# A change to a kernel

A Trainium2 kernel in raw Bass. Each change is traced through the code before it is run; then its result is given, and at the end why.

## The inputs

From the reference program:

~~~python
kernel_name = 'mk_decoder_preln_d4_seqx_r8_66ca7a'
~~~

The reference program's inputs, by name, type and shape:

~~~text
x: float32 [1, 1024, 128]
ctx_1024: float32 [1, 6404, 128]
mask_SxS_bc0: bool [1024, 1024]
mask_BxSxS2_if1: int32 [1, 1024, 6404]
mask_BxS2_bk0: bool [1, 6404]
mask_BxS2_if0: int32 [1, 6404]
L0_attn_Wq: float32 [128, 128]
L0_attn_Wk: float32 [32, 128]
L0_attn_Wv: float32 [32, 128]
L0_attn_Wp: float32 [128, 128]
L0_attn_q_gain: float32 [16]
L0_xattn_Wq: float32 [128, 128]
L0_xattn_Wk: float32 [128, 128]
L0_xattn_Wv: float32 [128, 128]
L0_xattn_hist_W: float32 [128, 256]
L0_xattn_hist_b: float32 [256]
L0_xattn_hist_ln_g: float32 [256]
L0_xattn_hist_ln_b: float32 [256]
L0_xattn_ctx_W1: float32 [256, 64]
L0_xattn_ctx_b1: float32 [64]
L0_xattn_ctx_W2: float32 [64, 1]
L0_xattn_ctx_b2: float32 [1]
L0_xattn_kg_W1: float32 [256, 128]
L0_xattn_kg_b1: float32 [128]
L0_xattn_kg_ln_g: float32 [128]
L0_xattn_kg_ln_b: float32 [128]
L0_xattn_kg_W2: float32 [128, 144]
L0_xattn_kg_b2: float32 [144]
L0_xattn_proj_W: float32 [128, 128]
L0_xattn_proj_b: float32 [128]
L0_ffn_Wg: float32 [128, 8]
L0_ffn_W1: float32 [8, 128, 256]
L0_ffn_W2: float32 [8, 256, 128]
L1_attn_time_decay: float32 [128]
L1_attn_time_first: float32 [128]
L1_attn_time_mix_k: float32 [1, 1, 128]
L1_attn_time_mix_v: float32 [1, 1, 128]
L1_attn_time_mix_r: float32 [1, 1, 128]
L1_attn_W_key: float32 [128, 128]
L1_attn_W_value: float32 [128, 128]
L1_attn_W_receptance: float32 [128, 128]
L1_attn_W_output: float32 [128, 128]
L1_xattn_Wq: float32 [128, 128]
L1_xattn_Wk: float32 [128, 128]
L1_xattn_Wv: float32 [128, 128]
L1_xattn_Wo: float32 [128, 128]
L1_xattn_bo: float32 [128]
L1_ffn_W1: float32 [128, 512]
L1_ffn_b1: float32 [512]
L1_ffn_W2: float32 [512, 128]
L1_ffn_b2: float32 [128]
L2_attn_w_qkv: float32 [384, 128]
L2_attn_w_out: float32 [128, 128]
L2_attn_b_out: float32 [128]
L2_attn_proj: float32 [8, 16, 128]
L2_xattn_q_w: float32 [128, 128]
L2_xattn_q_b: float32 [128]
L2_xattn_kv_w: float32 [128, 256]
L2_xattn_kv_b: float32 [256]
L2_xattn_proj_w: float32 [128, 128]
L2_xattn_proj_b: float32 [128]
L2_ffn_gate_w: bfloat16 [32, 128]
L2_ffn_bias: float32 [32]
L2_ffn_W1: bfloat16 [32, 128, 64]
L2_ffn_W3: bfloat16 [32, 128, 64]
L2_ffn_W2: bfloat16 [32, 64, 128]
L2_ffn_sw1: bfloat16 [64, 128]
L2_ffn_sw3: bfloat16 [64, 128]
L2_ffn_sw2: bfloat16 [128, 64]
L3_attn_Wq: float32 [4, 128, 128]
L3_attn_Wk: float32 [4, 128, 128]
L3_attn_Wv: float32 [4, 128, 128]
L3_attn_Wg: float32 [4, 128, 128]
L3_attn_Wo: float32 [4, 128, 128]
L3_attn_W1: float32 [4, 128, 256]
L3_attn_W2: float32 [4, 256, 128]
L3_attn_ln_scale: float32 [128]
L3_attn_ln_bias: float32 [128]
L3_attn_gn_scale: float32 [4, 128]
L3_attn_gn_bias: float32 [4, 128]
L3_xattn_Wk: float32 [128, 128]
L3_xattn_bk: float32 [128]
L3_xattn_Wv: float32 [128, 128]
L3_xattn_bv: float32 [128]
L3_xattn_Wq: float32 [128, 128]
L3_xattn_bq: float32 [128]
L3_xattn_Woff: float32 [80, 128]
L3_xattn_boff: float32 [80]
L3_xattn_Wo: float32 [128, 128]
L3_xattn_bo: float32 [128]
L3_ffn_W1: float32 [8, 128, 512]
L3_ffn_b1: float32 [8, 512]
L3_ffn_W2: float32 [8, 512, 128]
L3_ffn_b2: float32 [8, 128]
~~~

## The kernel

This version passes the check below. Parts that the changes do not touch are left out, as marked.

~~~python
from contextlib import ExitStack
import concourse.bass as bass
from concourse import mybir
P = 128
T = 1024
NT = T // P
D = 128
H = 16
HD = D // H
S = 6404
KT = (S + P - 1) // P
SP = KT * P
BANK = 512
# ... lines 14 to 28 left out
    def step(self, ins):
        ins.then_inc(self.sem, 1)
        self.n += 1
        self.eng.wait_ge(self.sem, self.base + self.n)
# ... lines 33 to 42 left out
    def sb(self, name, shape, dt=F32):
        return self.ctx.enter_context(self.nc.sbuf_tensor(self.unique(name), shape, dt))
# ... lines 45 to 68 left out
    def sb(self, name, shape, dt=F32):
        return self.ctx.enter_context(self.nc.sbuf_tensor(name, shape, dt))
# ... lines 71 to 75 left out
def setup(k, need):
# ... lines 77 to 81 left out
    with Stage(nc) as s:
# ... lines 83 to 111 left out
        def _(dve):
            nc.vector.memset(k.ones[:], 1.0).then_inc(zeroed, 1)
            dve.wait_ge(loaded, 16 * n_loads)
            nc.vector.tensor_copy(k.ident16[:], k.ident[:]).then_inc(zeroed, 1)
# ... lines 116 to 139 left out
        both = s.sb("both", [P, NT, 2])
# ... lines 141 to 690 left out
            before = g.sb("before", [P, P])
# ... lines 692 to 1060 left out
def cross(k, q, out, mask8=None, maskT=None):
# ... lines 1062 to 1074 left out
    with Stage(nc) as s:
# ... lines 1076 to 1154 left out
        def _(pe):
# ... lines 1156 to 1173 left out
            def queries(e):
# ... lines 1175 to 1177 left out
                for t in range(NT):
                    last = nc.tensor.transpose(ring(e)[:, 0:BANK].bitcast(BF16)[:, t * P:(t + 1) * P],
                                               qstack[:, p % 2, t].rearrange("p a r -> p (a r)"), k.ident16[:])
                last.then_inc(ring_filled, 1)
            def shifted(e):
# ... lines 1183 to 1186 left out
                for m in range(4):
                    last = nc.tensor.transpose(ring(e)[:, 0:BANK].bitcast(BF16)[:, m * P:(m + 1) * P],
                                               qstack[:, p % 2, 4 * b + m].rearrange("p a r -> p (a r)"), k.ident16[:])
# ... lines 1190 to 1382 left out
def mask_turned(k, mask8, maskT):
    nc = k.nc
    groups = [(t, range(a, min(a + 4, KT))) for t in range(NT) for a in range(0, KT, 4)]
    with Stage(nc) as s:
# ... lines 1387 to 1395 left out
        def _(pe):
            for i, (t, cs) in enumerate(groups):
                if i >= NBANK:
                    pe.wait_ge(odd_kept if i % 2 else even_kept, i // 2 - NBANK // 2 + 1)
                for j, c in enumerate(cs):
                    last = nc.tensor.matmul(k.ps[:, i % NBANK, j * P:(j + 1) * P], mask8[:, t, c * P:(c + 1) * P], k.ident16[:],
# ... lines 1402 to 1474 left out
def causal_attend(k, q, keys, values, later, out):
# ... lines 1476 to 1487 left out
    with Stage(nc) as s:
# ... lines 1489 to 1555 left out
        def _(pe):
            def turned(e, stack, first, last):
                for m, t in enumerate(range(first, last)):
                    done = nc.tensor.transpose(ring(e)[:, 0:BANK].bitcast(BF16)[:, m * P:(m + 1) * P],
                                               stack(t).rearrange("p a r -> p (a r)"), k.ident16[:])
# ... lines 1561 to 2581 left out
LAYERS, RH, RW, RF = 4, 8, 16, 256
# ... lines 2583 to 2588 left out
def last_tallies():
    by_pe, by_act, by_dve = Tally(), Tally(), Tally()
    for kind, n in last_steps():
        if kind == "chain":
            by_dve.add("var", n)
            by_act.add("dev", n)
            for i in range(LAYERS):
# ... lines 2596 to 2636 left out
def hash_gates(k, gate):
    nc = k.nc
    with Stage(nc) as g:
        a = g.sb("a", [P, NT])
        b = g.sb("b", [P, NT])
        c = g.sb("c", [P, NT])
        sign = g.sb("sign", [P, NT])
        eq = g.sb("eq", [P, NT, HASHED])
        order = g.sem("order")
        block = g.block()
        @block.vector
        def _(dve):
            o = InOrder(dve, order)
            o.step(nc.vector.tensor_tensor(a[:], k.h[:, :, 0], k.h[:, :, 1], ALU.add))
            o.step(nc.vector.tensor_scalar(sign[:], a[:], 0.0, None, ALU.is_ge))
            o.step(nc.vector.tensor_scalar(sign[:], sign[:], 2.0, -1.0, ALU.mult, ALU.add))
            o.step(nc.vector.tensor_tensor(a[:], a[:], sign[:], ALU.mult))
            floor(o, nc, b, a, c)
            o.step(nc.vector.tensor_tensor(a[:], b[:], sign[:], ALU.mult))
            for first in (True, False):
                o.step(nc.vector.tensor_scalar(sign[:], a[:], 1.0 / HASHED, None, ALU.mult))
                floor(o, nc, b, sign, c)
                o.step(nc.vector.scalar_tensor_tensor(out=a[:], in0=b[:], scalar=-float(HASHED), in1=a[:], op0=ALU.mult, op1=ALU.add))
                if first:
                    o.step(nc.vector.tensor_tensor(gate[:], mid(k.iota[:, 0:HASHED], NT), bc(a[:], [P, NT, HASHED]), ALU.is_equal))
                    o.step(nc.vector.tensor_scalar(a[:], a[:], 1.0, None, ALU.add))
            o.step(nc.vector.tensor_tensor(eq[:], mid(k.iota[:, 0:HASHED], NT), bc(a[:], [P, NT, HASHED]), ALU.is_equal))
            o.step(nc.vector.tensor_tensor(gate[:], gate[:], eq[:], ALU.add))
            o.step(nc.vector.tensor_scalar(gate[:], gate[:], 0.5, None, ALU.mult))
def layers_and_samples(k, hash_loads):
    nc, dr = k.nc, k.dram
    n = "L3_xattn_"
    full, rest = S // P, S % P
    W = CHUNK * P
    by_pe, by_act, by_dve = last_tallies()
    steps = last_steps()
    lines_of = k.table_dram.rearrange("r (h c) -> (r h) c", h=H)
    with Stage(nc) as s:
        table = s.sb("table", [P, 2, NT, 8])
        within = s.sb("within", [P, RH * P])
        powers_in = s.sb("powers_in", [P, 2 * RH])
        blocks = s.sb("blocks", [P, P + 1])
        grow = s.sb("grow", [P, P])
        head_of = s.sb("head_of", [P, RH])
        ln = s.sb("ln", [P, 2])
        raw = s.sb("raw", [P, LAYERS, 4, D])
        wo = s.sb("wo", [P, LAYERS, D])
        gn = s.sb("gn", [P, 2, LAYERS, D])
        w1 = s.sb("w1", [P, LAYERS, RF])
        w2 = s.sb("w2", [P, LAYERS, RF // P, D])
        bq = s.sb("bq", [P, D])
        bq_col = s.sb("bq_col", [P, 1])
        bo = s.sb("bo", [P, D])
        boff = s.sb("boff", [P, HN])
        where = s.sb("where", [P, NT, HN])
        head_row = s.sb("head_row", [P, HN])
        mask = s.sb("mask", [P, KT], I32)
        loads = [(table[:], dr["c_rot16"]), (within[:], dr["c_within"].rearrange("p h n -> p (h n)")),
                 (powers_in[:], dr["c_powers"].rearrange("p j h -> p (j h)")),
                 (blocks[:], dr["c_blocks"]), (grow[:], dr["c_grow"]), (head_of[:], dr["c_head_of"]),
                 (ln[:, 0:1], dr["L3_attn_ln_scale"].rearrange("(p a) -> p a", a=1)),
                 (ln[:, 1:2], dr["L3_attn_ln_bias"].rearrange("(p a) -> p a", a=1)),
                 (wo[:], dr["L3_attn_Wo"].rearrange("l p d -> p l d")),
                 (gn[:, 0], dr["L3_attn_gn_scale"].partition_broadcast(P)),
                 (gn[:, 1], dr["L3_attn_gn_bias"].partition_broadcast(P)),
                 (w1[:], dr["L3_attn_W1"].rearrange("l p f -> p l f")),
                 (bq[:], row(k, n + "bq", D)), (bq_col[:], dr[n + "bq"].rearrange("(p a) -> p a", a=1)),
                 (bo[:], row(k, n + "bo", D)), (boff[:], row(k, n + "boff", HN)),
                 (where[:], dr["c_where"]), (head_row[:], dr["c_head_row"]),
                 (mask[:, 0:full], dr["mask_BxS2_if0"][0, 0:full * P].rearrange("(t p) -> p t", p=P))]
        loads += hash_loads
        loads += [(w2[:, i], dr["L3_attn_W2"][i].rearrange("(c p) d -> p c d", p=P)) for i in range(LAYERS)]
        loads += [(raw[:, :, j, :], dr["L3_attn_W" + m].rearrange("l p d -> p l d")) for j, m in enumerate("qkvg")]
        ends = (mask[0:rest, full:full + 1], dr["mask_BxS2_if0"][0, full * P:S].rearrange("(p a) -> p a", a=1))
        loaded = s.sem("loaded")
        deformable_lines(k, loads, (mask[:, full:full + 1], dr["c_one32"]), ends, loaded)
        n_loads = 16 * (len(loads) + 2)
        mean_v = s.sb("mean_v", [P, LAYERS * RH])
        turn_c = s.sb("turn_c", [P, NT, RW])
        turn_s = s.sb("turn_s", [P, NT, 2, RW // 2])
# ... lines 2717 to 2722 stand in the diff
        stats = s.sb("stats", [P, CHUNK, 6])
        both = s.sb("both", [P, CHUNK, 2])
        var = s.sb("var", [P, CHUNK])
        dev = s.sb("dev", [P, CHUNK])
        inv = s.sb("inv", [P, CHUNK])
        t1 = s.sb("t1", [P, CHUNK, 2 * D])
        t2 = s.sb("t2", [P, CHUNK, 2 * D])
        rot = s.sb("rot", [P, CHUNK, 2 * D])
        rin = s.sb("rin", [P, CHUNK, D])
        vs = s.sb("vs", [P, CHUNK, D])
        silu = s.sb("silu", [P, CHUNK, D])
        kqT = k.hT[:, 0:2 * W]
        qv = s.sb("qv", [P, 2, W])
        kvm = s.sb("kvm", [P, CHUNK, D])
        state = s.sb("state", [P, LAYERS, CHUNK + 1, D])
        scale = hb
        lift = s.sb("lift", [P, CHUNK, D])
        prod = s.sb("prod", [P, CHUNK, RH * P])
        y = s.sb("y", [P, CHUNK, D])
        sq = kvm
        red = s.sb("red", [P, CHUNK * RH])
        dev_h = s.sb("dev_h", [P, CHUNK * RH])
        yT = s.sb("yT", [P, W])
        hid = t1[:].rearrange("p t n -> p (t n)")
        qpT = s.sb("qpT", [P, W])
        qp = k.h
        room = t2[:].rearrange("p t n -> p (t n)")
        pos, a, b = (room[:, j * CHUNK * HN:(j + 1) * CHUNK * HN].rearrange("p (t m) -> p t m", t=CHUNK) for j in range(3))
        c_ = rot[:].rearrange("p t n -> p (t n)")[:, 0:CHUNK * HN].rearrange("p (t m) -> p t m", t=CHUNK)
        index = s.sb("index", [P, NT, HN], U32)
        frac = s.sb("frac", [P, 2, NT, HN])
        line = s.sb("line", [P, 4, HN, LINE])
        room = prod[:].rearrange("p t n -> p (t n)")
        near = room[:, 0:HN * 2 * HD].rearrange("p (m d) -> p m d", m=HN)
        far = room[:, HN * 2 * HD:2 * HN * 2 * HD].rearrange("p (m d) -> p m d", m=HN)
        weighted = room[:, 2 * HN * 2 * HD:HN * 5 * HD].rearrange("p (m d) -> p m d", m=HN)
        score = s.sb("score", [P, HN])
        top = s.sb("top", [P, H])
        attended = s.sb("attended", [P, D])
        attT = s.sb("attT", [P, P])
        tensor_done = s.sem("tensor_done")
        scalar_done = s.sem("scalar_done")
        vector_done = s.sem("vector_done")
        counted = s.sem("counted")
        spread = s.sem("spread")
        order = s.sem("order")
        gathered = [s.sem(f"gathered{i}") for i in range(4)]
        block = s.block()
        def slot(c, j):
            return (CHUNK * c + j) % (CHUNK + 1)
        def pair(ap):
            return ap.rearrange("p (t n) -> p t n", n=P)
        @block.gpsimd
        def _(pool):
            for t in range(NT):
                if t % CHUNK == 0:
                    pool.wait_ge(vector_done, by_dve("index", t // CHUNK))
                if t >= 4:
                    pool.wait_ge(vector_done, by_dve("used", t - 4))
                for j in range(HN):
                    nc.gpsimd.indirect_dma_start(line[:, t % 4, j, :], None, lines_of,
                                                 bass.IndirectOffsetOnAxis(ap=index[:, t, j:j + 1], axis=0)).then_inc(gathered[t % 4], 16)
        @block.tensor
        def _(pe):
            def turn_tiles(bank, src):
# ... lines 2788 to 2803 stand in the diff
                            last = nc.tensor.transpose(k.ps[:, bank, j * P:(j + 1) * P], rot[:, j, m * D:(m + 1) * D], k.ident[:])
                    last.then_inc(tensor_done, 1)
                    pe.wait_ge(vector_done, by_dve("rin", c, i))
                    pe.wait_ge(scalar_done, by_act("v", c, i))
                    for j in range(CHUNK):
                        last = nc.tensor.matmul(k.ps[:, 7, j * P:(j + 1) * P], rin[:, j, :], vs[:, j, :], start=True, stop=True)
                    last.then_inc(tensor_done, 1)
                    def scores(two):
                        for j in (2 * two, 2 * two + 1):
                            for g in range(4):
                                rows = slice(32 * g, 32 * g + 32)
                                last = nc.tensor.matmul(k.ps[:, g, 2 * P * (j % 2):2 * P * (j % 2 + 1)], kqT[rows, j * P:(j + 1) * P],
                                                        qv[rows, :, j * P:(j + 1) * P], start=True, stop=True)
                        last.then_inc(tensor_done, 1)
                    def weigh(j):
                        acc = k.ps[:, 4, j * P:(j + 1) * P]
                        nc.tensor.matmul(acc, kqT[:, W + j * P:W + (j + 1) * P], state[:, i, slot(c, j), :], start=True, stop=False,
                                         skip_group_check=True)
                        for h in range(RH):
                            last = nc.tensor.matmul(acc[:, h * RW:(h + 1) * RW], prod[:, j, h * P:(h + 1) * P],
                                                    vs[:, j, h * RW:(h + 1) * RW], start=False, stop=True, skip_group_check=True)
                        return last
                    pe.wait_ge(scalar_done, by_act("silu", c, i))
# ... lines 2827 to 2832 stand in the diff
                    weigh(0)
                    pe.wait_ge(vector_done, by_dve("prod1", c, i))
                    scores(1)
                    weigh(1)
                    for j in (2, 3):
# ... lines 2838 to 2855 stand in the diff
                            last = nc.tensor.matmul(k.ps[:, 2, j * P:(j + 1) * P], hid[:, m * W + j * P:m * W + (j + 1) * P], w2[:, i, m, :],
                                                    start=(m == 0), stop=(m == 1))
                    last.then_inc(tensor_done, 1)
                pe.wait_ge(vector_done, by_dve("h3", c))
                turn_tiles(3, hb).then_inc(tensor_done, 1)
                pe.wait_ge(vector_done, by_dve("hT3", c))
                nc.tensor.matmul(k.ps[:, 4, 0:W], k.wT[n + "Wq"][:], hTc[:], start=True, stop=True).then_inc(tensor_done, 1)
                for j in range(CHUNK):
                    last = nc.tensor.matmul(k.ps[:, 1, j * P:(j + 1) * P], hTc[:, j * P:(j + 1) * P], k.wT[n + "Wq"][:], start=True, stop=True)
                last.then_inc(tensor_done, 1)
                pe.wait_ge(vector_done, by_dve("qpT", c))
                for j in range(CHUNK):
                    last = nc.tensor.matmul(k.ps[:, 2, j * HN:(j + 1) * HN], qpT[:, j * P:(j + 1) * P], k.wT[n + "Woff"][:], start=True, stop=True)
                last.then_inc(tensor_done, 1)
            def post(t):
                pe.wait_ge(vector_done, by_dve("sampled", t))
                nc.tensor.transpose(k.ps[:, 5, 0:P], attended[:], k.ident[:]).then_inc(tensor_done, 1)
                pe.wait_ge(vector_done, by_dve("sT", t))
                nc.tensor.matmul(k.ps[:, 5, P:2 * P], attT[:], k.wT[n + "Wo"][:], start=True, stop=True).then_inc(tensor_done, 1)
            pe.wait_ge(counted, 1)
            nc.tensor.matmul(k.ps[:, 5, 0:1], k.ones[:], few[:, 0:1], start=True, stop=True).then_inc(spread, 1)
            for kind, m in steps:
                if kind == "chain":
                    chain(m)
                else:
                    post(m)
        @block.scalar
        def _(act):
            def root(dst, src, at):
                act.wait_ge(vector_done, at)
                nc.scalar.activation(dst[:], src[:], ACT.Sqrt).then_inc(scalar_done, 1)
            def chain(c):
                root(dev, var, by_dve("var", c))
                for i in range(LAYERS):
                    root(dev, var, by_dve("var1", c, i))
                    act.wait_ge(tensor_done, by_pe("sides", c, i))
                    sides = k.ps[:, 2:4, :].rearrange("p b (t m d) -> p (b t) m d", t=2, m=2)
                    nc.scalar.copy(vs[:], sides[:, :, 0, :]).then_inc(scalar_done, 1)
                    nc.scalar.activation(silu[:], sides[:, :, 1, :], ACT.Silu).then_inc(scalar_done, 1)
                    act.wait_ge(tensor_done, by_pe("turns", c, i))
                    nc.scalar.copy(kqT[:, 0:W], k.ps[:, 6, :]).then_inc(scalar_done, 1)
                    root(dev_h, red, by_dve("var2", c, i))
                    root(dev, var, by_dve("var3", c, i))
                    act.wait_ge(tensor_done, by_pe("up", c, i))
                    nc.scalar.activation(hid, k.ps[:, 0:2, :].rearrange("p b n -> p (b n)"), ACT.Gelu_apprx_tanh).then_inc(scalar_done, 1)
                root(dev, var, by_dve("var4", c))
            def post(t):
                act.wait_ge(vector_done, by_dve("shifted", t))
                nc.scalar.activation(score[:], score[:], ACT.Exp).then_inc(scalar_done, 1)
            act.wait_ge(loaded, n_loads)
            for kind, m in steps:
                if kind == "chain":
                    chain(m)
                else:
                    post(m)
        @block.vector
        def _(dve):
            o = InOrder(dve, order)
            def centre(src, dst, stats, both, var, dev, inv, at, width):
                for j in range(width):
                    o.step(nc.vector.bn_stats(stats[:, j, :], src[j]))
                    o.step(nc.vector.bn_aggr(both[:, j, :], stats[:, j, :]))
                nc.vector.tensor_scalar(var[:], both[:, :, 1], 1e-5, None, ALU.add).then_inc(vector_done, 1)
                dve.wait_ge(scalar_done, at)
                o.step(nc.vector.reciprocal(inv[:], dev[:]))
                for j in range(width - 1):
                    o.step(nc.vector.tensor_scalar(dst[:, j, :], src[j], both[:, j, 0:1], inv[:, j:j + 1], ALU.subtract, ALU.mult))
                j = width - 1
                return nc.vector.tensor_scalar(dst[:, j, :], src[j], both[:, j, 0:1], inv[:, j:j + 1], ALU.subtract, ALU.mult)
            def heads(ap):
                return ap.rearrange("p t (h d) -> p t h d", d=RW)
            def members(ap, odd):
                return ap.rearrange("p t (h f two) -> p t h f two", two=2, f=RW // 2)[:, :, :, :, odd]
            def grown(c, i, j):
                return nc.vector.scalar_tensor_tensor(out=state[:, i, slot(c, j + 1), :], in0=state[:, i, slot(c, j), :],
                                                      scalar=blocks[:, P:P + 1], in1=kvm[:, j, :], op0=ALU.mult, op1=ALU.add)
            def retention(c, i):
                mine = [X[:, j, :] for j in range(CHUNK)]
                centre(mine, hb, stats, both, var, dev, inv, by_act("dev1", c, i), CHUNK).then_inc(vector_done, 1)
                dve.wait_ge(tensor_done, by_pe("hT1", c, i))
# ... lines 2936 to 2972 left out
                o.step(nc.vector.tensor_copy(y[:], pair(k.ps[:, 4, :])))
                o.step(nc.vector.tensor_tensor(sq[:], y[:], y[:], ALU.mult))
                by_head = y[:].rearrange("p t (h d) -> p (t h) d", d=RW)
                o.step(nc.vector.tensor_reduce(red[:], sq[:].rearrange("p t (h d) -> p (t h) d", d=RW), AX.X, ALU.add))
                nc.vector.tensor_scalar(red[:], red[:], 1.0 / RW, 1e-5, ALU.mult, ALU.add).then_inc(vector_done, 1)
                dve.wait_ge(scalar_done, by_act("dev2", c, i))
                o.step(nc.vector.reciprocal(red[:], dev_h[:]))
                o.step(nc.vector.tensor_tensor(by_head, by_head, bc(red[:], [P, CHUNK * RH, RW]), ALU.mult))
                o.step(nc.vector.tensor_tensor(y[:], y[:], scale[:], ALU.mult))
                nc.vector.tensor_tensor(y[:], y[:], lift[:], ALU.add).then_inc(vector_done, 1)
                dve.wait_ge(tensor_done, by_pe("yT", c, i))
                nc.vector.tensor_copy(yT[:], k.ps[:, 6, :]).then_inc(vector_done, 1)
                dve.wait_ge(tensor_done, by_pe("wo", c, i))
                o.step(nc.vector.tensor_tensor(X[:], X[:], pair(k.ps[:, 7, :]), ALU.add))
                centre(mine, hb, stats, both, var, dev, inv, by_act("dev3", c, i), CHUNK).then_inc(vector_done, 1)
                dve.wait_ge(tensor_done, by_pe("hT2", c, i))
                nc.vector.tensor_scalar(hTc[:], k.ps[:, 3, 0:W], ln[:, 0:1], ln[:, 1:2], ALU.mult, ALU.add).then_inc(vector_done, 1)
                dve.wait_ge(tensor_done, by_pe("down", c, i))
                o.step(nc.vector.tensor_tensor(X[:], X[:], pair(k.ps[:, 2, :]), ALU.add))
            def chain(c):
                ts = slice(CHUNK * c, CHUNK * c + CHUNK)
                outer = [k.x[:, CHUNK * c + j, :] for j in range(CHUNK)]
                o.step(centre(outer, X, stats, both, var, dev, inv, by_act("dev", c), CHUNK))
                for i in range(LAYERS):
                    retention(c, i)
                o.step(nc.vector.tensor_tensor(k.x[:, ts, :], k.x[:, ts, :], X[:], ALU.add))
                centre(outer, hb, stats, both, var, dev, inv, by_act("dev4", c), CHUNK).then_inc(vector_done, 1)
                dve.wait_ge(tensor_done, by_pe("hT3", c))
                nc.vector.tensor_copy(hTc[:], k.ps[:, 3, 0:W]).then_inc(vector_done, 1)
                dve.wait_ge(tensor_done, by_pe("qpT", c))
                nc.vector.tensor_scalar(qpT[:], k.ps[:, 4, 0:W], bq_col[:, 0:1], None, ALU.add).then_inc(vector_done, 1)
                dve.wait_ge(tensor_done, by_pe("qp", c))
                o.step(nc.vector.tensor_tensor(qp[:, ts, :], pair(k.ps[:, 1, 0:W]), mid(bq[:], CHUNK), ALU.add))
                dve.wait_ge(tensor_done, by_pe("off", c))
                o.step(nc.vector.tensor_tensor(pos[:], k.ps[:, 2, 0:CHUNK * HN].rearrange("p (t m) -> p t m", t=CHUNK),
                                               mid(boff[:], CHUNK), ALU.add))
                o.step(nc.vector.tensor_tensor(pos[:], pos[:], where[:, ts, :], ALU.add))
                o.step(nc.vector.tensor_scalar(a[:], pos[:], few[:, 2:3], None, ALU.mult))
                floor(o, nc, b, a, c_)
                o.step(nc.vector.scalar_tensor_tensor(out=pos[:], in0=b[:], scalar=few[:, 3:4], in1=pos[:], op0=ALU.mult, op1=ALU.add))
                o.step(nc.vector.tensor_scalar(a[:], pos[:], few[:, 1:2], 0.0, ALU.mult, ALU.is_lt))
                o.step(nc.vector.scalar_tensor_tensor(out=pos[:], in0=a[:], scalar=few[:, 1:2], in1=pos[:], op0=ALU.mult, op1=ALU.add))
                o.step(nc.vector.tensor_scalar(pos[:], pos[:], 1.0 / (S - 1), 2.0, ALU.mult, ALU.mult))
                o.step(nc.vector.tensor_scalar(pos[:], pos[:], -1.0, 1.0, ALU.add, ALU.add))
                o.step(nc.vector.tensor_scalar(pos[:], pos[:], float(S), -1.0, ALU.mult, ALU.add))
                o.step(nc.vector.tensor_scalar(pos[:], pos[:], 0.5, None, ALU.mult))
                floor(o, nc, b, pos, c_)
                o.step(nc.vector.tensor_tensor(frac[:, 1, ts, :], pos[:], b[:], ALU.subtract))
                o.step(nc.vector.tensor_scalar(b[:], b[:], -2.0, float(S), ALU.max, ALU.min))
                o.step(nc.vector.tensor_scalar(b[:], b[:], 2.0, float(H), ALU.add, ALU.mult))
                o.step(nc.vector.tensor_tensor(b[:], b[:], mid(head_row[:], CHUNK), ALU.add))
                nc.vector.tensor_copy(index[:, ts, :], b[:]).then_inc(vector_done, 1)
                o.step(nc.vector.tensor_scalar(frac[:, 0, ts, :], frac[:, 1, ts, :], -1.0, 1.0, ALU.mult, ALU.add))
            def post(t):
                dve.wait_ge(gathered[t % 4], 16 * HN * (t // 4 + 1))
                wide = [P, HN, 2 * HD]
                by_head = score[:].rearrange("p (h j) -> p h j", h=H)
                o.step(nc.vector.tensor_tensor(near[:], line[:, t % 4, :, 0:2 * HD], bc(frac[:, 0, t, :], wide), ALU.mult))
                nc.vector.tensor_tensor(far[:], line[:, t % 4, :, 2 * HD:LINE], bc(frac[:, 1, t, :], wide), ALU.mult).then_inc(vector_done, 1)
                dve.wait_ge(vector_done, by_dve("used", t))
                o.step(nc.vector.tensor_tensor(near[:], near[:], far[:], ALU.add))
                q = qp[:, t, :].rearrange("p (h d) -> p h d", h=H).unsqueeze(2).to_broadcast([P, H, NEAR, HD])
                o.step(nc.vector.tensor_tensor(weighted[:].rearrange("p (h j) d -> p h j d", h=H),
                                               near[:, :, 0:HD].rearrange("p (h j) d -> p h j d", h=H), q, ALU.mult))
                o.step(nc.vector.tensor_reduce(score[:], weighted[:], AX.X, ALU.add))
                o.step(nc.vector.tensor_scalar(score[:], score[:], 0.5 * HD ** -0.5, None, ALU.mult))
                o.step(nc.vector.tensor_reduce(top[:], by_head, AX.X, ALU.max))
                nc.vector.tensor_tensor(by_head, by_head, bc(top[:], [P, H, NEAR]), ALU.subtract).then_inc(vector_done, 1)
                dve.wait_ge(scalar_done, by_act("exp", t))
                o.step(nc.vector.tensor_reduce(top[:], by_head, AX.X, ALU.add))
                o.step(nc.vector.reciprocal(top[:], top[:]))
                o.step(nc.vector.tensor_scalar(top[:], top[:], 0.5, None, ALU.mult))
                o.step(nc.vector.tensor_tensor(by_head, by_head, bc(top[:], [P, H, NEAR]), ALU.mult))
                o.step(nc.vector.tensor_tensor(weighted[:], near[:, :, HD:2 * HD], bc(score[:], [P, HN, HD]), ALU.mult))
                nc.vector.tensor_reduce(attended[:].rearrange("p (h d) -> p h d", h=H),
                                        weighted[:].rearrange("p (h j) d -> p h d j", h=H), AX.X, ALU.add).then_inc(vector_done, 1)
                dve.wait_ge(tensor_done, by_pe("sT", t))
                nc.vector.tensor_copy(attT[:], k.ps[:, 5, 0:P]).then_inc(vector_done, 1)
                mine = k.x[:, t, :]
                dve.wait_ge(tensor_done, by_pe("ao", t))
# ... lines 3053 to 3058 stand in the diff
            by_head_v = raw[:, :, 2, :].rearrange("p l (h d) -> p l h d", d=RW)
            o.step(nc.vector.tensor_reduce(mean_v[:].rearrange("p (l h) -> p l h", l=LAYERS), by_head_v, AX.X, ALU.add))
            o.step(nc.vector.tensor_scalar(mean_v[:], mean_v[:], 1.0 / RW, None, ALU.mult))
            o.step(nc.vector.tensor_tensor(by_head_v, by_head_v,
                                           bc(mean_v[:].rearrange("p (l h) -> p l h", l=LAYERS), [P, LAYERS, RH, RW]), ALU.subtract))
            by_two = turn_c[:].rearrange("p t (f two) -> p t f two", two=2)
            o.step(nc.vector.tensor_copy(by_two, bc(table[:, 0], [P, NT, RW // 2, 2])))
            o.step(nc.vector.tensor_scalar(turn_s[:, :, 0, :], table[:, 1], -1.0, None, ALU.mult))
            o.step(nc.vector.tensor_copy(turn_s[:, :, 1, :], table[:, 1]))
            o.step(nc.vector.tensor_reduce(parity[:], head_of[:].rearrange("p (g v) -> p v g", v=2), AX.X, ALU.add))
            dve.wait_ge(spread, 1)
            o.step(nc.vector.tensor_scalar(few[:, 1:2], k.ps[:, 5, 0:1], -1.0, None, ALU.add))
            o.step(nc.vector.reciprocal(few[:, 2:3], few[:, 1:2]))
            o.step(nc.vector.tensor_scalar(few[:, 3:4], few[:, 1:2], -1.0, None, ALU.mult))
            for kind, m in steps:
                if kind == "chain":
                    chain(m)
                else:
                    post(m)
def deformable_lines(k, loads, first_mask, last_mask, loaded):
    nc, dr = k.nc, k.dram
    n = "L3_xattn_"
    table = k.table_dram
    with Stage(nc) as g:
        bias = g.sb("bias", [P, 2, D])
        wkv = g.sb("wkv", [P, 2 * D])
        zero = g.sb("zero", [1, H * LINE])
        lines = g.sb("lines", [P, 3, H, 2, 2, HD])
        ctxz = g.sb("ctxz", [P, SP + P])
        load(k, [(bias[:, 0, :], row(k, n + "bk", D)), (bias[:, 1, :], row(k, n + "bv", D))])
        with Stage(nc) as f:
            ctxT = context_turned(k, f)
            with Stage(nc) as e:
                done = e.sem("done")
                block = e.block()
                @block.vector
                def _(dve):
                    nc.vector.memset(ctxz[:, 0:2], 0.0).then_inc(done, 1)
                    nc.vector.memset(ctxz[:, S + 2:SP + P], 0.0).then_inc(done, 1)
                    nc.vector.memset(zero[:], 0.0).then_inc(done, 1)
                    nc.vector.tensor_copy(wkv[:, 0:D], k.wT[n + "Wk"][:]).then_inc(done, 1)
                    nc.vector.tensor_copy(wkv[:, D:2 * D], k.wT[n + "Wv"][:]).then_inc(done, 1)
                    nc.vector.tensor_copy(ctxz[:, 2:S + 2], ctxT[:, 0:S]).then_inc(done, 1)
        with Stage(nc) as f:
            product = f.sem("product")
            line_ready = f.sem("line_ready")
            stored = [f.sem(f"stored{i}") for i in range(3)]
            block = f.block()
            @block.scalar
            def _(act):
                with nc.allow_non_contiguous_dma("a few small vectors lie by partition"):
                    act.dma_start(*first_mask).then_inc(loaded, 16)
                    for dst, src in loads:
                        act.dma_start(dst, src).then_inc(loaded, 16)
                    act.wait_ge(loaded, 16 * (len(loads) + 1))
                    act.dma_start(*last_mask).then_inc(loaded, 16)
            @block.tensor
            def _(pe):
                for t in range(KT):
                    if t >= 4:
                        pe.wait_ge(line_ready, 2 * (t - 3))
                    for nb in range(2):
                        last = nc.tensor.matmul(k.ps[:, 2 * (t % 4) + nb, 0:2 * D], ctxz[:, t * P + nb:t * P + nb + P], wkv[:],
                                                start=True, stop=True)
                    last.then_inc(product, 1)
            @block.vector
            def _(dve):
                both = bias[:].rearrange("p c (h d) -> p h c d", h=H)
                for t in range(KT):
                    dve.wait_ge(product, t + 1)
                    if t >= 3:
                        dve.wait_ge(stored[t % 3], 16 * (t // 3))
                    for nb in range(2):
                        src = k.ps[:, 2 * (t % 4) + nb, 0:2 * D].rearrange("p (c h d) -> p h c d", c=2, h=H)
                        nc.vector.tensor_tensor(lines[:, t % 3, :, nb], src, both, ALU.add).then_inc(line_ready, 1)
            @block.sync
            def _(sp):
                for t in range(KT):
                    sp.wait_ge(line_ready, 2 * t + 2)
                    sp.dma_start(table[t * P:(t + 1) * P, :],
# ... lines 3139 to 3149 left out
def build(nc, dram, out, need=SUBLAYERS):
    k = Core(nc, dram)
    Stage.names = {}
    with k.ctx:
# ... lines 3154 to 3157 left out
        k.ident16 = k.sb("ident16", [P, P], BF16)
# ... lines 3159 to 3161 left out
        k.ps = k.ctx.enter_context(nc.psum_tensor("ps", [P, NBANK, BANK], F32))
# ... lines 3163 to 3189 left out
        both = np.stack([np.cos(ang), np.sin(ang)]).astype(f)
# ... lines 3191 to 3226 left out
~~~

## The check

Each version is built for the chip and then run in the instruction-level simulator with its race detector on. The run must end, and the outputs must be finite and agree with the reference within bounds. A version can fail by a data race, a semaphore race, a deadlock, NaN or inf, wrong values, a read of memory that it has not written, or a refusal by the build. The simulator fills memory that was never written with NaN and refuses most reads of bytes that still belong to an earlier tile.

## Change 1, to the kernel above

~~~diff
--- before.py
+++ after.py
@@ -2717,6 +2717,7 @@
         parity = s.sb("parity", [P, 2])
         free = s.sb("free", [P, KT])
         few = s.sb("few", [P, 4])
+        idle = s.sb("idle", [P, BANK], BF16)
         X = s.sb("X", [P, CHUNK, D])
         hb = s.sb("hb", [P, CHUNK, D])
         hTc = s.sb("hTc", [P, W])
@@ -2788,16 +2789,24 @@
                 for j in range(CHUNK):
                     last = nc.tensor.transpose(k.ps[:, bank, j * P:(j + 1) * P], src[:, j, :], k.ident[:])
                 return last
+            def between(c, i, n):
+                if c == 0 or i >= LAYERS // 2:
+                    for _ in range(n):
+                        nc.tensor.matmul(k.ps[:, 5, :], k.ident16[:], idle[:], start=True, stop=True)
             def chain(c):
                 for i in range(LAYERS):
+                    if (c, i) != (0, 0):
+                        between(c, i, 12)
                     pe.wait_ge(vector_done, by_dve("h1", c, i))
                     turn_tiles(4, hb).then_inc(tensor_done, 1)
+                    between(c, i, 2)
                     pe.wait_ge(vector_done, by_dve("hT1", c, i))
                     for m in range(2):
                         for j in range(CHUNK):
                             last = nc.tensor.matmul(k.ps[:, 2 * m + j // 2, 2 * P * (j % 2):2 * P * (j % 2 + 1)], hTc[:, j * P:(j + 1) * P],
                                                     raw[:, i, 2 * m:2 * m + 2, :].rearrange("p m d -> p (m d)"), start=True, stop=True)
                         last.then_inc(tensor_done, 1)
+                    between(c, i, 4)
                     for m, bank, made in ((0, 4, "rotq"), (1, 6, "rotk")):
                         pe.wait_ge(vector_done, by_dve(made, c, i))
                         for j in range(CHUNK):
@@ -2827,6 +2836,7 @@
                     pe.wait_ge(scalar_done, by_act("kq", c, i))
                     pe.wait_ge(vector_done, by_dve("qv", c, i))
                     scores(0)
+                    between(c, i, 6)
                     pe.wait_ge(vector_done, by_dve("qin", c, i))
                     pe.wait_ge(vector_done, by_dve("state", c, i))
                     pe.wait_ge(vector_done, by_dve("prod0", c, i))
@@ -2838,18 +2848,23 @@
                         pe.wait_ge(vector_done, by_dve(f"prod{j}", c, i))
                         last = weigh(j)
                     last.then_inc(tensor_done, 1)
+                    between(c, i, 12)
                     pe.wait_ge(vector_done, by_dve("y", c, i))
                     turn_tiles(6, y).then_inc(tensor_done, 1)
+                    between(c, i, 2)
                     pe.wait_ge(vector_done, by_dve("yT", c, i))
                     for j in range(CHUNK):
                         last = nc.tensor.matmul(k.ps[:, 7, j * P:(j + 1) * P], yT[:, j * P:(j + 1) * P], wo[:, i, :], start=True, stop=True)
                     last.then_inc(tensor_done, 1)
+                    between(c, i, 12)
                     pe.wait_ge(vector_done, by_dve("h2", c, i))
                     turn_tiles(3, hb).then_inc(tensor_done, 1)
+                    between(c, i, 2)
                     pe.wait_ge(vector_done, by_dve("hT2", c, i))
                     for m in range(2):
                         last = nc.tensor.matmul(k.ps[:, m, :], w1[:, i, m * P:(m + 1) * P], hTc[:], start=True, stop=True)
                     last.then_inc(tensor_done, 1)
+                    between(c, i, 2)
                     pe.wait_ge(scalar_done, by_act("hid", c, i))
                     for j in range(CHUNK):
                         for m in range(2):
@@ -3053,6 +3068,7 @@
                 o.step(nc.vector.tensor_tensor(mine, mine, k.ps[:, 5, P:2 * P], ALU.add))
                 o.step(nc.vector.tensor_tensor(mine, mine, bo[:], ALU.add))
             o.step(nc.vector.memset(state[:], 0.0))
+            o.step(nc.vector.memset(idle[:], 0.0))
             dve.wait_ge(loaded, n_loads)
             o.step(nc.vector.tensor_scalar(free[:], mask[:], -1.0, 1.0, ALU.mult, ALU.add))
             nc.vector.tensor_reduce(few[:, 0:1], free[:], AX.X, ALU.add).then_inc(counted, 1)
~~~

### Trace

1. The diff, hunk by hunk.
- Hunk 1: a new SBUF tensor `idle`, [P, 512] BF16, 1024 bytes per partition, between `few` and `X`.
- Hunk 2: a helper `between(c, i, n)` issues n matmuls into `k.ps[:, 5, :]` from `k.ident16` and `idle`. It does so only if `c == 0 or i >= 2` (LAYERS is 4). Calls are placed before `h1` (12, except at (0, 0)), after the hb turn (2), and after the q/k/v/g products (4).
- Hunk 3: 6 after `scores(0)`.
- Hunk 4: 12 after the weigh increment, 2 after the y turn, 12 after the wo product, 2 after the `turn_tiles(3, hb)`, 2 after the up product.
- Hunk 5: DVE zeroes `idle` with `o.step` right after the `state` memset.
Apart from `order`, no semaphore target, tally or wait is altered.

2. Operand legality. The stationary operand is `ident16`, [128, 128] BF16, allocated in `build` and written by `nc.vector.tensor_copy(k.ident16[:], k.ident[:])` in setup. The moving operand is [128, 512] BF16. Contraction is over 128 partitions. The output is [128, 512] fp32, which is 2048 bytes, exactly one bank. Both inputs share a dtype, and earlier stages already use `ident16` as a TensorE operand. Start partitions are all 0. Nothing here breaks a rule.

3. Is `idle` written before its first read? At (c, i) = (0, 0) the leading call is skipped by `if (c, i) != (0, 0)`. PE then executes `pe.wait_ge(vector_done, by_dve("h1", c, i))`, turns hb, and only then issues the first two idle matmuls. The h1 increment comes from `centre(...)` in `retention(0, 0)`, inside `chain(0)`. On DVE that follows `o.step(nc.vector.memset(idle[:], 0.0))`, whose step increments `order` and waits for that count. The memset has therefore completed before h1 can be counted. `idle` is never written again, so no write-after-read arises.

4. Does the extra step disturb `order`? `step` does `self.n += 1` and waits for `base + n`, and the same DVE stream both raises and awaits it. One more step shifts every later target by one along with its increments. The `vector_done` and `counted` counts do not include it.

5. Bank 5, the start. PE writes column 0 with `nc.tensor.matmul(k.ps[:, 5, 0:1], ...)` and increments `spread`. DVE reads `k.ps[:, 5, 0:1]` into `few[:, 1:2]`. Could the first idle matmul overwrite or collide with that read? The read is an `o.step` placed before `for kind, m in steps`, so it has finished before any chain instruction of DVE. The idle matmuls at (0, 0) follow PE's wait on h1(0, 0), which is later still. The skipped call at (0, 0) is exactly the one that would have lacked this protection.

6. Bank 5 within a chain. PE's chain writes are: hb turns to 4, products to banks 0–3, rotq to 4 and rotk to 6, `rin` products to 7, scores to banks 0–3, weigh to 4, y turn to 6, wo to 7, hb turn to 3, up to 0 and 1, down to 2. After the layers come 3, 4, 1 and 2. None is bank 5. ACT reads banks 2:4, 6 and 0:2. The printed DVE chain lines read banks 4, 6, 7, 3, 2 and 1. The middle of `retention` is left out, but PE puts no result into bank 5 in a chain for it to fetch. No other engine is seen in bank 5 during idle matmuls.

7. Bank 5 across posts. `post(t)` on PE transposes into 0:P and multiplies into P:2P; DVE reads 0:P into `attT` and then `o.step(nc.vector.tensor_tensor(mine, mine, k.ps[:, 5, P:2 * P], ALU.add))`. PE does not wait for this last read at the end of its post. If a chain with c = 1 follows post(3), could idle matmuls hit the bank while DVE still reads?
- For c = 1, i = 0 and i = 1, `between` issues nothing.
- The first idle matmuls are the 12 before h1(1, 2). By then PE has passed h1(1, 0), whose increment DVE makes in `chain(1)`.
- DVE walks the same `steps` list, so chain(1) on DVE is behind every post ahead of it, and the `mine` read is a waited step.
So that read is over. The body of `last_steps` is left out, yet this argument holds for any placement of posts ahead of chain(1). Chain 0 cannot follow a post of its own tiles, since a post needs `qp` and `index` from it.

8. The reverse direction: chain then post. The last idle matmuls of a chain are the two after the up product at i = 3. PE then issues down, the hT3 turn and so on, then the post's transpose into bank 5. The Trainium skill's TensorE page states that matmuls start and complete in program order, so PSUM writes land in issue order. DVE reads bank 5 only after `by_pe("sT", t)`, attached to the post's own transpose. Its data is not overwritten by an idle zero, because no idle matmul sits between the transpose and the read.

9. Open accumulation groups. `start=True` clears written-bits of the whole bank, as the PSUM page says, but only that bank, here 5. `weigh` keeps its group in bank 4 and no `between` is called inside it: the 6 come after `scores(0)` and before `weigh(0)`. The down pair m = 0, 1 in bank 2 has none within. Bank 5's own groups are single matmuls with start and stop. The partial sums are unaffected.

10. Increments. In each place `last.then_inc(tensor_done, 1)` or `turn_tiles(...).then_inc(...)` is attached before the call, and `between` returns nothing and does not rebind `last`. Its parameter `n` is local and hides the string `n` only inside the helper; `k.wT[n + "Wq"]` still sees the string. `tensor_done` counts are unchanged, and the idle matmuls have no waits, so they can only delay PE. No cycle can come from them.

11. Space and old contents. 1 KiB is added; the printed tensors of this stage come to roughly 148 KiB with HN at 80 (the length of `L3_xattn_boff`), and the core tensors are left out, so the total cannot be formed. The growth is small. `idle` may lie over bytes of the closed `deformable_lines` stage, such as `wkv` or `zero`. The completion waits of its sync queue are in omitted lines, so an early overlap with a store cannot be judged; the `state` memset already runs at the same point of the stage.

12. Weighing. No fault was found. The riskiest new access is the full-bank write to bank 5 near the DVE reads there. It is closed by the h1 wait at the start, and at chain 1 by `i >= LAYERS // 2` together with h1(1, 0). Values are untouched because the zeros land only where nothing is live. The residual risk is SBUF room and the unseen tail of the earlier stage. The forecast is a pass.

Verdict before the run: it passes the check (chance of passing: 92 in 100).

### Result

The version passed the check. It also gave the right result on a Trainium2 chip.

## Why change 1 passed

A near version failed with a data race:

~~~text
PsumBankConflict: PSUM bank conflict (core 0): DVE READ(ps) and the earlier PE WRITE(ps) both use PSUM bank 5, partitions 0-31, and nothing orders them: the earlier instruction is PE instruction #20957 and engine DVE is only synchronized with PE instructions through #20945.
Prior Instruction I-54004 :  PE Matmult out=[dt.float32@ps_set+2560:[[4096, 128], [1, 512]]] in=[dt.bfloat16@idle_1_set:[[512, 128], [1, 512]], dt.bfloat16@ident16_set:[[128, 128], [1, 128]]] start_tensor_calc=True stop_tensor_calc=True tile_size=(128, 128) tile_position=(0, 0) 
[cut]
~~~

From that version to this one:

~~~diff
--- before.py
+++ after.py
@@ -2796,5 +2796,6 @@
             def chain(c):
                 for i in range(LAYERS):
-                    between(c, i, 12)
+                    if (c, i) != (0, 0):
+                        between(c, i, 12)
                     pe.wait_ge(vector_done, by_dve("h1", c, i))
                     turn_tiles(4, hb).then_inc(tensor_done, 1)
~~~

The tight place is PSUM bank 5 at the start of the block. PE puts the mask count there with `nc.tensor.matmul(k.ps[:, 5, 0:1], ...)` and raises `spread`. DVE reads it with `nc.vector.tensor_scalar(few[:, 1:2], k.ps[:, 5, 0:1], ...)`.

PE does not wait for that read before it enters `chain(0)`. Its first wait there is `pe.wait_ge(vector_done, by_dve("h1", c, i))`. The read is a waited `o.step` ahead of DVE's own `chain(0)`, so reaching h1 proves that it has finished.

`if (c, i) != (0, 0):` keeps all idle matmuls behind that wait. In the near version twelve of them stood before it. Its message names a PE write at `ps_set+2560`, which is 5 × 512, with `idle` as the moving operand, and a DVE read of bank 5. DVE was synchronized only through #20945, likely the `spread` matmul; #20957 is twelve later, likely the last idle matmul of that group. The DVE instruction is cut from the message, but the count read is the likely one.

The rule is in the message and on the PSUM page: two engines in one bank and quadrant must be ordered, and the PSUM page counts a collision as an error on the chip. For chain 1, `i >= LAYERS // 2` keeps idle matmuls behind h1(1, 0), hence behind any earlier post's read of `k.ps[:, 5, P:2 * P]`.

The trace in hindsight. The forecast was right. Step 5 decided it: it named the DVE read of `k.ps[:, 5, 0:1]`, the h1 wait that closes it, and the skipped call as the one without protection. The near version's message bears this out. Step 6 rested partly on the left-out middle of `retention`, step 7 on the left-out body of `last_steps`, and step 11 on omitted lines of `deformable_lines`. The pass settles the room in SBUF and shows no race reported over the old bytes under `idle`.

To carry over. When filler matmuls are added to a PSUM bank that also carries a small result, check for the first trip that PE has passed a wait proving the other engine's read of that result is over. A semaphore that only announces PE's own result does not prove it.
